# A change to a kernel

A Trainium2 kernel in Tile. Each change is traced through the code before it is run; then its result is given, and at the end why.

## The inputs

The reference program's inputs, by name, type and shape:

~~~text
x: float32 [2, 256, 64, 64]
L0_conv_gn_gamma: float32 [256]
L0_conv_gn_beta: float32 [256]
L0_conv_w_qkv: float32 [768, 256]
L0_conv_w_proj: float32 [256, 256]
L0_conv_b_proj: float32 [256]
L1_conv_W: float32 [256, 4]
L1_conv_b: float32 [256]
L2_conv_w1: float32 [64, 256]
L2_conv_bn1_g: float32 [64]
L2_conv_bn1_b: float32 [64]
L2_conv_bn1_m: float32 [64]
L2_conv_bn1_v: float32 [64]
L2_conv_woff: float32 [27, 64, 3, 3]
L2_conv_boff: float32 [27]
L2_conv_w2: float32 [64, 64, 3, 3]
L2_conv_dcn_b: float32 [64]
L2_conv_bn2_g: float32 [64]
L2_conv_bn2_b: float32 [64]
L2_conv_bn2_m: float32 [64]
L2_conv_bn2_v: float32 [64]
L2_conv_w3: float32 [256, 64]
L2_conv_bn3_g: float32 [256]
L2_conv_bn3_b: float32 [256]
L2_conv_bn3_m: float32 [256]
L2_conv_bn3_v: float32 [256]
L3_conv_gn1_g: float32 [256]
L3_conv_gn1_b: float32 [256]
L3_conv_dw1: float32 [256, 1, 7, 7]
L3_conv_pw1: float32 [18, 256, 1, 1]
L3_conv_pwb1: float32 [18]
L3_conv_w1: float32 [256, 256, 3, 3]
L3_conv_b1: float32 [256]
L3_conv_gn2_g: float32 [256]
L3_conv_gn2_b: float32 [256]
L3_conv_dw2: float32 [256, 1, 7, 7]
L3_conv_pw2: float32 [18, 256, 1, 1]
L3_conv_pwb2: float32 [18]
L3_conv_w2: float32 [256, 256, 3, 3]
L3_conv_b2: float32 [256]
~~~

## The kernel

This version passes the check below. Parts that the changes do not touch are left out, as marked.

~~~python
import heapq
import itertools
from collections import deque
from contextlib import ExitStack
import concourse.bass as bass
import concourse.tile as tile
from concourse import mybir
from concourse.bass_utils import run_bass_kernel_spmd
from concourse.masks import make_identity
F32 = mybir.dt.float32
BF16 = mybir.dt.bfloat16
I32 = mybir.dt.int32
# ... lines 13 to 15 left out
PSUM = bass.MemoryType.PSUM
DRAM = bass.MemoryType.DRAM
P = 128
B, C, H, W = 2, 256, 64, 64
HW = H * W
NB = HW // 512
CM = 64
K2 = 9
EPS = 1e-5
DWK = 7
EARLY = 2
GH, GW = H + 1, W + 2
# ... lines 28 to 30 left out
V_GN_G, V_GN_B, V_CB = (26, 32), (28, 34), (30, 36)
V_COLS = 38
class Bank:
# ... lines 34 to 38 left out
    def later(self, f):
        if self.put_off:
            self.late.append(f)
        else:
            f()
# ... lines 44 to 46 left out
class Net:
    def __init__(self, ctx, tc, a, out):
        self.tc, self.nc, self.a, self.out = tc, tc.nc, a, out
        nc = self.nc
        const = ctx.enter_context(tc.tile_pool(name="const", bufs=1))
        self.small = ctx.enter_context(tc.tile_pool(name="small", bufs=2))
        dram = ctx.enter_context(tc.tile_pool(name="dram", bufs=1, space=DRAM))
# ... lines 54 to 57 left out
        self.sel = const.tile([P, 32], F32, name="sel")
        self.shift = const.tile([P, DWK, 32], F32, name="shift")
        self.later = [(self.sel, a["sel"]), (self.shift, a["shift"])]
        self.img2, self.img3, self.x2d = [], [], []
        self.xn_d, self.xa_d = [], []
        for b in range(B):
            self.img2.append(dram.tile([GH * GW, 2 * CM], F32, name=f"img2_{b}"))
            self.img3.append(dram.tile([GH * GW, 2 * C], F32, name=f"img3_{b}"))
            self.x2d.append(dram.tile([C, HW], F32, name=f"x2d_{b}"))
            self.xn_d.append(dram.tile([C, HW], F32, name=f"xn_{b}"))
            self.xa_d.append(dram.tile([C, HW], F32, name=f"xa_{b}"))
# ... lines 69 to 142 left out
    def attention(self, bott):
        tc, nc, a = self.tc, self.nc, self.a
        with ExitStack() as ctx:
            wp = ctx.enter_context(tc.tile_pool(name="att_w", bufs=1))
            xp = ctx.enter_context(tc.tile_pool(name="att_x", bufs=4))
            qp = ctx.enter_context(tc.tile_pool(name="att_q", bufs=2))
            kp = ctx.enter_context(tc.tile_pool(name="att_k", bufs=5))
            vp = ctx.enter_context(tc.tile_pool(name="att_v", bufs=6))
            ep = ctx.enter_context(tc.tile_pool(name="att_e", bufs=4))
            etp = ctx.enter_context(tc.tile_pool(name="att_et", bufs=2))
            work = ctx.enter_context(tc.tile_pool(name="att_work", bufs=2))
            one = ctx.enter_context(tc.tile_pool(name="att_one", bufs=1))
            bt = bott.pools(ctx)
            psc = ctx.enter_context(tc.tile_pool(name="att_sc", bufs=2, space=PSUM))
# ... lines 157 to 160 left out
            def rows(t):
# ... lines 162 to 214 left out
            def make_q(u, i, x, dst):
# ... lines 216 to 225 left out
                def copy():
                    nc.scalar.mul(t, dst, 64**-0.5)
                    for j in range(2):
                        nc.sync.dma_start(s[halves[j], :], t[halves[1 - j], :])
# ... lines 230 to 256 left out
            def position_term(i):
                pt = psc.tile([P, 2, 512], F32, name="sc")
# ... lines 259 to 271 left out
            def begin():
# ... lines 273 to 279 left out
                xs = {}
# ... lines 281 to 283 left out
                for c in range(4):
# ... lines 285 to 289 left out
                    k[0].append(kp.tile([P, 2, 512], F32, name="k"))
# ... lines 291 to 295 left out
                    v[0].append(vp.tile([P, 8, P], F32, name="v"))
# ... lines 297 to 316 left out
            last = len(units) * per_unit
# ... lines 318 to 357 left out
            class Block:
# ... lines 359 to 400 left out
                def spread(self):
                    pt = ps([P, 512])[:64, :P]
# ... lines 403 to 408 left out
                    for h in range(2):
                        src = d[8 * h : 8 * h + 8].rearrange("(c t) q -> c (t q)", t=2)
# ... lines 411 to 426 left out
                def fetch(self):
# ... lines 428 to 430 left out
                    if hp == 0:
                        src = rows(Block.pos_d)[:, :, 512 * i : 512 * i + 512]
                        self.pos = one.tile([P, 2, 512], F32, name="pos")
                        nc.sync.dma_start(self.pos, src)
                def project(self, ob):
# ... lines 436 to 452 left out
                    if ob == 1:
                        nc.sync.dma_start(
                            rows(self.xa_d[b])[:, :, 512 * i : 512 * i + 512], self.res
                        )
                def second_layer(self):
                    bott.first(units[self.u][0], self.i // 2, self.res, bt, ps)
# ... lines 459 to 484 left out
            def exponentials(n, s):
# ... lines 486 to 488 left out
                nc.scalar.activation(
                    e.rearrange("p j n -> p (j n)"), s, AF.Exp,
                    bias=blk.low[:, g, c : c + 1], accum_out=blk.sum[:, g, c : c + 1],
                )
                return e
            def turn(e):
                out = [ptp.tile([P, 8, 64], F32, name="tt") for _ in range(2)]
                for m in range(8):
                    for half, pt in zip(halves, out):
                        nc.tensor.transpose(
                            pt[:, m, :],
# ... lines 500 to 503 left out
            def keep(n, pts, engine):
# ... lines 505 to 507 left out
                for j, pt in enumerate(pts):
                    at = P * t + 64 * j
                    dst = ets[n // 4][:, :, h, at : at + 64]
                    if j and (u < 2 or h == 0 or t):
                        if engine == "DVE":
                            nc.vector.tensor_copy(dst, pt)
                    elif engine == "ACT":
                        nc.scalar.copy(dst, pt)
            def attend(n):
                j, part = divmod(n, 4)
                u, i, c, _, _ = parts(4 * j)
                if part == 0:
                    now["av"] = pav.tile([P, 256], F32, name="av")
                for m in (2 * part, 2 * part + 1):
                    for h in range(2):
                        nc.tensor.matmul(
                            now["av"][halves[h], :],
                            lhsT=v[u][c][:, m, halves[h]],
                            rhs=ets[j][:, m, h, :],
                            start=(m == 0),
                            stop=(m == 7),
                        )
                if part == 3:
# ... lines 531 to 536 stand in the diff
            nc.gpsimd.memset(share, 0.0)
            ets, now = {}, {}
            back = []
            def background(count):
                for g in list(back):
                    while count:
                        r = next(g, None)
                        if r is None:
                            back.remove(g)
                            break
                        if not r:
                            break
# ... lines 549 to 553 left out
            while n < last + 4 or back or more or any(own.values()):
                u, d = divmod(n, per_unit)
                if d == 0 and u < len(units):
                    plan_unit(u)
                    if u == 0:
                        back.append(prepare(1))
                    if u == 1:
                        back.append(bott.before(0, bt, ps))
                    if u == 2:
                        back.append(first_batch())
                    if u == 3:
                        back.insert(0, bott.before(1, bt, ps))
                        back.append(self.early_samples(bott, bt, held, xp, vp, kp, ps))
                def small(at):
                    steps = own.pop(at, ())
# ... lines 569 to 572 left out
                if n - 1 in pts:
                    p = pts.pop(n - 1)
# ... lines 575 to 577 left out
                sc = [scores(m) for m in (n + 2, n + 3) if m < last]
                for m in range(len(sc)):
                    lowest(n + 2 + m, sc[m])
                if n < last:
                    p = turn(e.pop(n))
                    keep(n, p, "DVE")
                if sc:
                    e[n + 2] = exponentials(n + 2, sc[0])
                if n < last:
                    keep(n, p, "ACT")
                small(n)
                if 4 <= n < last + 4:
                    attend(n - 4)
                    attend(n - 3)
                small(n + 1)
                if n < last:
                    pts[n + 1] = turn(e.pop(n + 1))
                if sc:
# ... lines 596 to 602 stand in the diff
        nc = self.nc
        p = pool.tile([P, 4, K2, 2], F32, name="pos")
        off = pt[:, :, 0 : 2 * K2].rearrange("p j (k t) -> p j k t", t=2)
        nc.vector.tensor_tensor(p, off, base[:, 4 * i : 4 * i + 4], ALU.add)
        if mask:
            mk = pool.tile([P, 4, K2], F32, name="mask")
            nc.vector.tensor_scalar_max(mk, pt[:, :, 2 * K2 : 3 * K2], -87.0)
        yield False
        if mask:
            nc.scalar.activation(mk, mk, AF.Exp, scale=-1.0)
        nc.vector.tensor_scalar(p, p, float(H), -1.0, ALU.min, ALU.max)
        whole = pool.tile([P, 4, K2, 2], I32, name="whole")
        nc.vector.tensor_copy(whole, p)
        yield True
        f = pool.tile([P, 4, K2, 2], F32, name="floor")
        nc.vector.tensor_copy(f, whole)
        g = pool.tile([P, 4, K2, 2], F32, name="above")
        nc.vector.tensor_tensor(g, f, p, ALU.is_gt)
        yield False
        nc.vector.tensor_tensor(f, f, g, ALU.subtract)
        nc.vector.tensor_scalar_min(f, f, float(H - 1))
        w = pool.tile([P, 2, 4, K2, 2], F32, name="wt")
        nc.vector.tensor_tensor(w[:, 1], p, f, ALU.subtract)
        yield False
        nc.vector.tensor_scalar(w[:, 0], w[:, 1], -1.0, 1.0, ALU.mult, ALU.add)
        at = pool.tile([P, 4, K2], F32, name="at")
        nc.vector.scalar_tensor_tensor(
            at, f[:, :, :, 0], float(GW), f[:, :, :, 1], ALU.mult, ALU.add
        )
        nc.vector.tensor_scalar_add(idx, at, float(GW + 1))
        yield True
        if mask:
            nc.vector.tensor_scalar_add(mk, mk, 1.0)
            nc.vector.reciprocal(mk, mk)
            yield False
            for s in range(2):
                nc.vector.tensor_mul(w[:, s, :, :, 1], w[:, s, :, :, 1], mk)
            yield False
        for s in range(4):
            nc.vector.tensor_mul(w4[:, :, :, s], w[:, s % 2, :, :, 0], w[:, s // 2, :, :, 1])
        yield True
    def filters(self, wf, cb, dw, pw):
        T = DWK * DWK
        self.nc.vector.tensor_tensor(
            wf,
            dw[:, cb].unsqueeze(2).to_broadcast([P, T, 2 * K2]),
            pw[:, cb].unsqueeze(1).to_broadcast([P, T, 2 * K2]),
            ALU.mult,
        )
    def offsets(self, i, srcs, wt, bias, base, idx, w4, pool, wide, ps, odp=None, y0=0, later=lambda f: f()):
        nc, half, size = self.nc, DWK // 2, DWK
        m = size * 2 * K2
        pd = ps([P, 512])
        order = [half] + [t for t in range(size) if t != half]
        n = 0
        for s, src in enumerate(srcs):
            for t in order:
                y = 8 * i + t - half
                r0, r1 = max(0, -y), min(8, H - y)
                nc.tensor.matmul(
                    pd[:m, r0 * W : r1 * W],
                    lhsT=wt(s, t),
                    rhs=src[:, (y + r0 - y0) * W : (y + r1 - y0) * W],
# ... lines 666 to 670 left out
        later(
            lambda: nc.scalar.copy(
                wide[:m, :, half : half + W], pd[:m].rearrange("p (r w) -> p r w", w=W)
# ... lines 674 to 677 left out
        sums = pz.rearrange("p (r w) -> p r w", w=W)
        for t in range(size):
            g = t % 4
            nc.tensor.matmul(
                sums[32 * g : 32 * g + 32],
                lhsT=self.shift[:m, t, :],
                rhs=wide[:m, :, t : t + W],
# ... lines 685 to 688 left out
        od = odp() if odp else pool.tile([P, 512], F32, name="od")
        later(lambda: nc.scalar.activation(od, pz, AF.Identity, bias=bias))
        yield
        pt = ps([P, 4, 32])
        for j in range(4):
            nc.tensor.matmul(
                pt[:, j, :], lhsT=od[:, j * P : (j + 1) * P], rhs=self.sel, start=True, stop=True
            )
        yield "bank"
        for _ in self.corners(i, pt, False, base, idx, w4, pool):
            yield
    def gather(self, dst, img, idx):
        self.nc.gpsimd.indirect_dma_start(
            out=dst,
            out_offset=None,
            in_=img,
            in_offset=bass.IndirectOffsetOnAxis(ap=idx, axis=0),
        )
    class Bottleneck:
        GROUPS = [(0, 1), (2, 3), (4, 5), (6, 7), (8,)]
        CORNERS = NB + EARLY + 1
        def __init__(self, ctx, net):
            self.net = net
            nc, a, tc = net.nc, net.a, net.tc
# ... lines 713 to 718 stand in the diff
            self.woff = wp.tile([CM, K2, 32], F32, name="woff")
            self.w2 = wp.tile([P, 5, CM], F32, name="w2")
            self.w3 = wp.tile([CM, C], F32, name="w3")
            self.gmask = wp.tile([P, P], F32, name="gmask3")
            self.base = wp.tile([P, HW // P, K2, 2], F32, name="base")
            net.later += [
                (self.w1, a["bw1"]),
                (self.woff, a["woff"]),
                (self.w2[:, 0:4, :], a["bw2"][0:512].rearrange("(c p) o -> p c o", p=P)),
                (self.w2[0:64, 4, :], a["bw2"][512:576]),
                (self.w3, a["bw3"]),
                (self.gmask, a["gmask"][:, 1, :]),
                (self.base, a["base"]),
            ]
            self.stats = {}
            self.boff = wp.tile([P, 1], F32, name="boff")
            nc.vector.memset(self.boff, 0.0)
            nc.vector.tensor_copy(self.boff[32:64], net.vec[0:32, V_BOFF : V_BOFF + 1])
            self.od = wp.tile([P, 512], F32, name="bod")
            nc.gpsimd.memset(self.od, 0.0)
# ... lines 739 to 747 stand in the diff
            self.net.nc.sync.dma_start(
                t, src.rearrange("(cb p) n -> p cb n", p=P)[:, :, 512 * i : 512 * i + 512]
            )
            return t
        def first(self, b, i, x, pools, ps):
            net, nc, h = self.net, self.net.nc, self.h
            s, t = net.bn_s, net.bn_t
            def rows(i):
                if (b, i) not in h:
                    h[b, i] = pools["h"].tile([CM, 10 * W], F32, name="h")
                return h[b, i]
# ... lines 759 to 768 left out
            where = [(rows(i), 1, 0, 4), (rows(i), 5, 4, 4)]
            if i > 0:
                where.append((rows(i - 1), 9, 0, 1))
            if i < NB - 1:
                where.append((rows(i + 1), 0, 7, 1))
            def copy():
                for dst, r, r0, n in where:
                    p = slice(0, CM) if r0 < 4 else slice(CM, P)
                    r0 %= 4
                    nc.scalar.activation(
                        dst[:, r * W : (r + n) * W], pc[p, r0 * W : (r0 + n) * W], AF.Relu,
                        scale=s[p, 0:1], bias=t[p, 0:1],
                    )
            ps.later(copy)
            self.blocks[b] = i + 1
        def before(self, b, pools, ps):
            net, nc = self.net, self.net.nc
            work, h = pools["work"], self.h
            img = net.img2[b].rearrange("(y x) (s c) -> y x s c", x=GW, c=CM)
            def image(i):
                pt = ps([P, 4, CM])
                for j in range(4):
                    nc.tensor.transpose(
                        pt[:, j, :], h[b, i][:, W + j * P : W + j * P + P], net.ident[:CM, :CM]
                    )
                t = work.tile([P, 4, CM], F32, name="imgt")
                nc.vector.tensor_copy(t, pt)
                for r in range(2):
                    for s in range(2):
                        y0 = 8 * i + r + 1 - s
# ... lines 799 to 857 stand in the diff
            steps = []
            for i in range(NB):
                for g in range(5):
                    for j in range(4) if g < 4 else (0, 2):
                        steps.append((i, g, (j,) if g < 4 else (j, j + 1)))
            fours = {}
            def gather(n):
                if n < len(steps):
                    i, g, js = steps[n]
                    fours[n] = pools["g"].tile([P, 2, 4, CM], F32, name="bfour")
                    for m, (j, k) in enumerate((j, k) for j in js for k in self.GROUPS[g]):
                        net.gather(fours[n][:, m].rearrange("p s c -> p (s c)"), net.img2[b], self.idx[b, i][:, j, k : k + 1])
            def weigh(n):
                i, g, js = steps[n]
                four, ks = fours.pop(n), self.GROUPS[g]
                w = self.w4[b, i]
                w = w[:, js[0], ks[0] : ks[0] + 2, :] if g < 4 else w[:, js[0] : js[0] + 2, ks[0], :]
                nc.vector.tensor_tensor(
                    four, four, w.unsqueeze(3).to_broadcast([P, 2, 4, CM]), ALU.mult
                )
                return four
            def add(n, four, sampled):
                i, g, js = steps[n]
                engine = (nc.gpsimd, nc.vector)[b]
                sm = pools["s"].tile([P, 2, CM], F32, name="bsmp")
                engine.tensor_add(four[:, :, 0:2, :], four[:, :, 0:2, :], four[:, :, 2:4, :])
                engine.tensor_add(sm, four[:, :, 0, :], four[:, :, 1, :])
                if g < 4:
                    sampled.append(sm.rearrange("p n f -> p (n f)"))
                else:
                    sampled.extend(sm[:, m, :] for m in range(2))
            def transpose(g, sampled):
                n = CM * len(self.GROUPS[g])
                pt = ps([P, 512])
                for j, sm in enumerate(sampled):
                    nc.tensor.transpose(pt[:n, j * P : (j + 1) * P], sm[:, :n], net.ident)
                st = pools["t"].tile([P, 512], F32, name="bst")
                ps.later(lambda: nc.scalar.copy(st[:n], pt[:n]))
                return st
            def second(sts):
                out = ps([P, 256])
                for g, st in enumerate(sts):
# ... lines 900 to 908 left out
                h2 = pools["t"].tile([P, 512], F32, name="bst")[:CM]
                def copy():
                    for j in range(2):
                        p = slice(CM * j, CM * j + CM)
                        nc.scalar.activation(
                            h2[:, 256 * j : 256 * j + 256], out[p], AF.Relu,
                            scale=s[p, 1:2], bias=t[p, 1:2],
                        )
                ps.later(copy)
# ... lines 918 to 926 left out
            def fourth(i, ob, x):
                xs = x[:, ob, :]
                nc.vector.tensor_scalar(xs, xs, t[:, 2 + ob : 3 + ob], 0.0, ALU.add, ALU.max)
                nc.vector.bn_stats(self.stats[b][:, ob, i, :], xs)
            while b not in self.done:
                yield False
            self.stats[b] = net.norm_stats()
            ahead = self.ahead
            for n in range(ahead):
                gather(n)
                yield "a"
            sampled, todo, order = [], [], itertools.count()
            def later(n, f):
                heapq.heappush(todo, (n, next(order), f))
            for n, (i, g, js) in enumerate(steps):
# ... lines 942 to 945 left out
                four = weigh(n)
                yield "b"
                add(n, four, sampled)
# ... lines 949 to 953 left out
                later(n + 2, lambda g=g, sm=sampled, sts=sts: sts.append(transpose(g, sm)))
                sampled = []
                if g == 4:
                    del self.idx[b, i]
                    later(n + 3, lambda sts=sts, h2=h2: h2.append(second(sts)))
                    for ob in range(2):
                        def out(i=i, ob=ob, x=x):
                            fourth(i, ob, x)
                            if ob == 1:
                                dst = net.x2d[b].rearrange("(cb p) n -> p cb n", p=P)
                                nc.sync.dma_start(dst[:, :, 512 * i : 512 * i + 512], x)
                        later(
                            n + 5 + 2 * ob, lambda i=i, ob=ob, x=x, h2=h2: third(i, ob, h2[0], x)
                        )
                        later(n + 6 + 2 * ob, out)
            while todo:
                heapq.heappop(todo)[2]()
                yield "any"
    def early_image(self, bott, pools, ps):
        nc, x2d = self.nc, self.x2d[0]
        sc, sh = self.norm_scale(bott.stats[0], bott.gmask, V_GN_G[0], V_GN_B[0], ps)
        yield True
        v = self.img3[0].rearrange("(y x) (s c) -> y x s c", x=GW, c=C)
        ahead = bott.block(pools["x"], x2d, 0)
        for i in range(NB):
            x = ahead
            if i < NB - 1:
                ahead = bott.block(pools["x"], x2d, i + 1)
            for cb in range(2):
                nc.scalar.activation(
                    x[:, cb, :], x[:, cb, :], AF.Relu,
                    scale=sc[:, cb : cb + 1], bias=sh[:, cb : cb + 1],
                )
            dst = self.xn_d[0].rearrange("(cb p) n -> p cb n", p=P)
            nc.sync.dma_start(dst[:, :, 512 * i : 512 * i + 512], x)
            yield True
            for g in range(2):
                pt = ps([P, 2, C])
                for j in range(2):
                    px = (2 * g + j) * P
                    for cb in range(2):
                        nc.tensor.transpose(
                            pt[:, j, cb * P : cb * P + P], x[:, cb, px : px + P], self.ident
                        )
                t = pools["g"].tile([P, 2, 4, CM], F32, name="bfour")
                t = t.rearrange("p j s c -> p j (s c)")
                nc.vector.tensor_copy(t, pt)
                for r in range(2):
                    for s in range(2):
                        y0 = 8 * i + 4 * g + r + 1 - s
                        dst = v[y0 : y0 + 3 : 2, 1 : W + 1, s, :].rearrange("j x c -> x j c")
                        nc.sync.dma_start(dst, t[64 * r : 64 * r + 64])
                yield True
    def early_samples(self, bott, pools, held, xp, vp, kp, ps):
        nc, a = self.nc, self.a
        T, half = DWK * DWK, DWK // 2
        xs = [vp.tile([P, 8, P], F32, name="v").rearrange("p m c -> p (m c)") for _ in range(2)]
        src = self.xn_d[0].rearrange("(cb p) n -> p cb n", p=P)
        def rows(i):
            return max(0, 8 * i - half), min(H, 8 * i + 8 + half)
        def load(i):
            y0, y1 = rows(i)
            for cb in range(2):
                nc.sync.dma_start(xs[cb][:, : (y1 - y0) * W], src[:, cb, y0 * W : y1 * W])
        xbs = [xp.tile([P, 2, 512], F32, name="xb") for _ in range(4)]
        held.append(xbs.pop())
        t = pools["t"].tile([P, 512], F32, name="bst")
        dw = t[:, : 2 * T].rearrange("p (c t) -> p c t", c=2)
        pw = t[:, 2 * T : 2 * T + 4 * K2].rearrange("p (c o) -> p c o", c=2)
# ... lines 1023 to 1048 stand in the diff
            idx = bott.corner.tile([P, 4, K2], I32, name="bidx")
            w4 = self.early[i] = bott.corner.tile([P, 4, K2, 4], F32, name="bw4")
            steps = self.offsets(
                i, xs,
                lambda s, row: wf[s][:, DWK * row : DWK * row + DWK, :].rearrange(
                    "p t o -> p (t o)"
                ),
                self.vec[:, V_PWB : V_PWB + 1],
                bott.base, idx, w4, pools["work"], wide, ps,
                odp=lambda: pools["t"].tile([P, 512], F32, name="bst"), y0=rows(i)[0],
                later=ps.later,
            )
            mine = False
            for done in steps:
                if done == "bank":
                    continue
                while bott.lock and not mine:
                    yield False
                bott.lock = mine = True
                yield True
# ... lines 1069 to 1074 stand in the diff
    def deform(self, bott):
        tc, nc, a = self.tc, self.nc, self.a
        with ExitStack() as ctx:
            gp = ctx.enter_context(tc.tile_pool(name="df_g", bufs=10))
# ... lines 1079 to 1085 stand in the diff
            ptp = ctx.enter_context(tc.tile_pool(name="df_pt", bufs=2, space=PSUM))
            pop = ctx.enter_context(tc.tile_pool(name="df_po", bufs=1, space=PSUM))
            T = DWK * DWK
            ps = Bank(pmisc)
            def pd(shape):
                return pdw.tile(shape, F32, name="pd")
            x, stats = {}, dict(bott.stats)
            def load(b, src, pool):
                x[b] = pool.tile([P, 2, HW], F32, name=f"x{b}")
                src = src.rearrange("(cb p) n -> p cb n", p=P)
                for i in range(4):
                    cols = slice(1024 * i, 1024 * i + 1024)
                    queue = (nc.gpsimd, nc.sync)[b]
                    queue.dma_start(x[b][:, :, cols], src[:, :, cols])
            base = bott.base
            def offset_weights(l):
# ... lines 1102 to 1104 left out
                pw = wp.tile([P, 2, 2 * K2], F32, name="pw")
# ... lines 1106 to 1108 left out
                self.wf = wp.tile([P, 2, T, 2 * K2], F32, name="wf")
                for cb in range(2):
                    self.filters(self.wf[:, cb], cb, dw, pw)
                    yield
            wc = {}
            def conv_weight(l, k):
                src = a["dcw"][l].rearrange("(c p) o -> p c o", p=P)
                wc[k] = wp.tile([P, 2, C], F32, name=f"wc{k}")
                queue = (nc.gpsimd, nc.sync)[l]
                queue.dma_start(wc[k], src[:, 2 * k : 2 * k + 2, :])
            def image(b, l):
                if l == 0:
                    load(b, self.x2d[b], ctx.enter_context(tc.tile_pool(name="df_x1", bufs=1)))
                sc, sh = yield from self.norm_steps(
                    stats[b], bott.gmask, V_GN_G[l], V_GN_B[l], ps
                )
                yield
                v = self.img3[b].rearrange("(y x) (s c) -> y x s c", x=GW, c=C)
                for i in range(NB):
                    for cb in range(2):
                        xs = x[b][:, cb, 512 * i : 512 * i + 512]
                        nc.scalar.activation(
                            xs, xs, AF.Relu, scale=sc[:, cb : cb + 1], bias=sh[:, cb : cb + 1]
                        )
                        yield
                    t = work.tile([P, 4, C], F32, name="imgt")
                    for g in range(2):
                        pt = ps([P, 2, C])
                        for j in range(2):
                            px = (4 * i + g * 2 + j) * P
                            for cb in range(2):
                                nc.tensor.transpose(
                                    pt[:, j, cb * P : cb * P + P],
# ... lines 1142 to 1145 left out
                        nc.vector.tensor_copy(t[:, g * 2 : g * 2 + 2, :], pt)
                        if g == 1:
                            for r in range(2):
                                for s in range(2):
                                    y0 = 8 * i + r + 1 - s
                                    dst = v[y0 : y0 + 7 : 2, 1 : W + 1, s, :]
                                    nc.sync.dma_start(
                                        dst.rearrange("j x c -> x j c"),
# ... lines 1154 to 1156 left out
            IMAGE = 4 + 6 * NB + 1
            corners = {(0, 0, i): (None, w4) for i, w4 in self.early.items()}
            def offsets(b, l):
                if b == 0:
                    yield from offset_weights(l)
                wf = self.wf
                for i in range(EARLY if (b, l) == (0, 0) else 0, NB):
                    idx = cp.tile([P, 4, K2], I32, name="didx")
                    w4 = cp.tile([P, 4, K2, 4], F32, name="dw4")
                    corners[b, l, i] = idx, w4
                    yield from self.offsets(
                        i,
                        [x[b][:, cb, :] for cb in range(2)],
                        lambda s, row: wf[:, s, DWK * row : DWK * row + DWK, :].rearrange(
                            "p t o -> p (t o)"
                        ),
                        self.vec[:, V_PWB + l : V_PWB + l + 1],
                        base, idx, w4, work, ods[i % 2], pd,
                    )
# ... lines 1176 to 1183 left out
            fours, smps, pts, sts, outs, ress = {}, {}, {}, {}, {}, {}
# ... lines 1185 to 1188 left out
            def gather(s):
                if s < ALL:
                    n, i, k, j = parts(s)
                    b, l = layers[n]
                    fours[s] = gp.tile([P, 4, C], F32, name="four")
                    four = fours[s].rearrange("p s c -> p (s c)")
                    if n == 0 and i < EARLY:
                        queue = nc.gpsimd if s < AHEAD else nc.sync
                        m = 4 * k + j
                        queue.dma_start(four, self.samp_d[i][m * P : m * P + P, :])
                        return
                    idx = corners[b, l, i][0]
                    self.gather(four, self.img3[b], idx[:, j, k : k + 1])
            def weight(s, c):
                n, i, k, j = parts(s)
                w4 = corners[(*layers[n], i)][1]
                return w4[:, j, k, c : c + 1]
            def first(s):
                if s < ALL:
                    smps[s] = sp.tile([P, C], F32, name="smp")
                    nc.scalar.mul(smps[s], fours[s][:, 0], weight(s, 0))
            def others(s):
                if s < ALL:
                    four = fours.pop(s)
                    for c in range(1, 4):
                        nc.vector.scalar_tensor_tensor(
                            smps[s], four[:, c], weight(s, c), smps[s], ALU.mult, ALU.add
                        )
            def turn(s):
                if 0 <= s < ALL:
                    u, j = divmod(s, 4)
                    if j == 0:
                        pts[u] = ptp.tile([P, 2, 512], F32, name="pt")
                    smp = smps.pop(s)
# ... lines 1223 to 1228 left out
            def evacuate(u):
                if 0 <= 4 * u < ALL:
                    sts[u] = tp.tile([P, 2, 512], F32, name="st")
                    nc.scalar.copy(sts[u], pts.pop(u))
            def product(u, q, s):
                if not 0 <= 4 * u < ALL:
                    return
                n, i, k, _ = parts(4 * u)
                ob, c = divmod(q, 2)
                if k == 0 and c == 0:
                    outs[ob] = pop.tile([P, 512], F32, name=f"out{ob}")
                nc.tensor.matmul(
# ... lines 1241 to 1244 left out
                    stop=(k == K2 - 1 and c == 1),
                )
                if q == 3:
                    del sts[u]
                    if n == 1 and i == NB - 1:
                        conv_weight(1, k)
                if k == K2 - 1 and c == 1:
                    finish(n, i, ob, s)
            def finish(n, i, ob, s):
                b, l = layers[n]
                out = outs[ob]
                cols = slice(512 * i, 512 * i + 512)
                rows = slice(ob * P, ob * P + P)
                bias = self.vec[:, V_CB[l] + ob : V_CB[l] + ob + 1]
                if l == 0:
                    xs = x[b][:, ob, cols]
                    def first_layer():
                        nc.scalar.activation(xs, out, AF.Identity, bias=bias)
                    due.setdefault(s + 1, []).append(first_layer)
                    due.setdefault(s + 3, []).append(
                        lambda: nc.vector.bn_stats(stats[b][:, ob, i, :], xs)
                    )
                else:
                    res = work.tile([P, 512], F32, name="res")
                    nc.sync.dma_start(res, self.x2d[b][rows, cols])
                    def second_layer():
                        nc.vector.scalar_tensor_tensor(res, out, bias, res, ALU.add, ALU.add)
                        nc.sync.dma_start(self.out[b, rows, cols], res)
                    due.setdefault(s + 2, []).append(second_layer)
            class Side:
                def __init__(self, start, rate, steps, more=lambda s: 0):
                    self.start, self.rate, self.steps, self.count = start, rate, steps, 0
                    self.more = more
                def follow(self, s):
                    while self.steps and self.count < self.rate * (s - self.start) + self.more(s):
                        self.count += 1
                        try:
                            next(self.steps)
                        except StopIteration:
# ... lines 1284 to 1290 stand in the diff
            conv_weight(0, AHEAD)
            begun = offsets(0, 0)
            next(begun)
# ... lines 1294 to 1299 stand in the diff
            for s in range(ALL + 12):
                n = s // LAYER
                if s == LAYER:
                    stats[1] = self.norm_stats()
                gather(s + AHEAD)
                first(s + 1)
                others(s)
                if (s - 6) % 4 == 0:
                    evacuate((s - 6) // 4)
                product(*divmod(s - 7, 4), s)
# ... lines 1310 to 1315 stand in the diff
                        seconds = None
                        stats[1] = bott.stats[1]
                        inner.close()
                        images.append(Side(s, 0.9, image(*layers[1])))
                if s % LAYER == LAYER // 2 and 1 <= n < len(layers) - 1:
                    images.append(
                        Side(s, IMAGE / (LAYER // 2 - LEAD - 12), image(*layers[n + 1]))
                    )
                if s % LAYER == LAYER - LEAD - 8 and n + 1 < len(layers):
                    for o in images + offs:
                        for _ in o.steps or ():
                            pass
                    images, offs = [], []
                    offs.append(Side(s, OFFS / BLOCK, offsets(*layers[n + 1])))
                for o in images + offs:
                    o.follow(s)
    def run(self):
        with ExitStack() as ctx:
            bott = self.Bottleneck(ctx, self)
            engines = mybir.EngineType
            ctx.enter_context(
# ... lines 1337 to 1340 left out
            self.attention(bott)
            self.deform(bott)
def _layout(i):
# ... lines 1344 to 1351 left out
    for s in ("v", "g", "m", "b"):
        vec += [f"L2_conv_bn{n}_{s}" for n in (1, 2, 3)]
# ... lines 1354 to 1364 left out
    arrays = {
# ... lines 1366 to 1371 left out
        "woff": padded(i["L2_conv_woff"].reshape(27, CM, K2).transpose(1, 2, 0)),
# ... lines 1373 to 1375 left out
        "pw": np.stack(
            [blocks(i[f"L3_conv_pw{n}"].reshape(2 * K2, C).T) for n in (1, 2)]
# ... lines 1378 to 1384 left out
    row = one[:, None, None] - 2 * K2 * np.arange(DWK)[None, :, None]
    arrays["shift"] = ((row == np.arange(32)) & (row < 2 * K2)).astype(np.float32)
    arrays["sel"] = (one[:, None] % 32 == np.arange(32)[None, :]).astype(np.float32)
    tap = np.arange(K2)
    pixel = np.arange(HW // P)[None, :] * P + one[:, None]
    arrays["base"] = np.stack(
        [
            (pixel // W)[:, :, None] + tap // 3 - 1,
            (pixel % W)[:, :, None] + tap % 3 - 1,
# ... lines 1394 to 1416 left out
~~~

## The check

Each version is built for the chip and then run in the instruction-level simulator with its race detector on. The run must end, and the outputs must be finite and agree with the reference within bounds. A version can fail by a data race, a semaphore race, a deadlock, NaN or inf, wrong values, a read of memory that it has not written, or a refusal by the build. The simulator fills memory that was never written with NaN and refuses most reads of bytes that still belong to an earlier tile. Tile gives a tile its slot at its first write; tiles of one tag take their slots in the order in which the code first writes them, while other ready work may be reordered; a deadlock over slots is found when the kernel is built.

## Change 1, to the kernel above

~~~diff
--- before.py
+++ after.py
@@ -531,6 +531,7 @@
                     blocks[j // 4].product(c, now["av"])
                     del ets[j]
             def first_batch():
+                yield from bott.last(0, bt, ps)
                 yield from bott.conv(0, bt, ps)
                 yield from self.early_image(bott, bt, ps)
             share = one.tile([P, 64], F32, name="share")
@@ -596,7 +597,7 @@
                     e[n + 3] = exponentials(n + 3, sc[1])
                 if u or n % 8 == 0:
                     background(1)
-                for _ in range(1 + (n % 16 in (10, 14))):
+                for _ in range(1 + (n % 16 in (10, 12, 14))):
                     more = self.sample()
                 n += 2
     def corners(self, i, pt, mask, base, idx, w4, pool):
@@ -713,6 +714,10 @@
             wp = ctx.enter_context(tc.tile_pool(name="bt_w", bufs=1))
             self.corner = ctx.enter_context(tc.tile_pool(name="bt_c", bufs=self.CORNERS))
             self.idx, self.w4 = {}, {}
+            self.kept = {
+                n: ctx.enter_context(tc.tile_pool(name=f"bt_{n}", bufs=bufs))
+                for n, bufs in (("h", 3), ("work", 1))
+            }
             self.lock = False
             self.h, self.blocks, self.done = {}, [0] * B, set()
             self.w1 = wp.tile([P, 2, CM], F32, name="w1")
@@ -739,9 +744,9 @@
         def pools(self, ctx, gathers=5):
             self.ahead = gathers - 1
             tc = self.net.tc
-            return {
+            return self.kept | {
                 n: ctx.enter_context(tc.tile_pool(name=f"bt_{n}", bufs=bufs))
-                for n, bufs in (("g", gathers), ("s", 8), ("t", 6), ("h", 3), ("x", 2), ("work", 1))
+                for n, bufs in (("g", gathers), ("s", 8), ("t", 6), ("x", 2))
             }
         def block(self, pool, src, i):
             t = pool.tile([P, 2, 512], F32, name="bx")
@@ -799,59 +804,62 @@
                         dst = img[y0 : y0 + 7 : 2, 1 : W + 1, s, :].rearrange("j x c -> x j c")
                         queue = nc.scalar if b == 1 and i == NB - 1 and s else nc.sync
                         queue.dma_start(dst, t[64 * r : 64 * r + 64, :, :])
-            def offsets(i):
-                pd = ps([P, 512])
-                src = h.pop((b, i))
-                for n, t in enumerate((1, 0, 2)):
-                    y = 8 * i + t - 1
-                    r0, r1 = max(0, -y), min(8, H - y)
-                    nc.tensor.matmul(
-                        pd[:96, r0 * W : r1 * W],
-                        lhsT=self.woff[:, 3 * t : 3 * t + 3, :].rearrange("p t o -> p (t o)"),
-                        rhs=src[:, (t + r0) * W : (t + r1) * W],
-                        start=(n == 0),
-                        stop=(n == 2),
-                    )
-                rows, view = (v.rearrange("p (r w) -> p r w", w=W) for v in (pd, self.od))
-                def copy(ts):
-                    for t in ts:
-                        d = t - 1
-                        c0, c1 = max(0, -d), min(W, W - d)
-                        g = slice(32 * t, 32 * t + 32)
-                        dst, src = view[g, :, c0:c1], rows[g, :, c0 + d : c1 + d]
-                        if t == 2:
-                            nc.vector.tensor_scalar_add(dst, src, self.boff[g])
-                        else:
-                            nc.scalar.activation(dst, src, AF.Identity, bias=self.boff[g])
-                copy((2,))
-                ps.later(lambda: copy((0, 1)))
-                yield "any"
-                for _ in range((1, 6)[b]):
-                    yield False
-                while self.lock or len(self.idx) == self.CORNERS:
-                    yield False
-                self.lock = True
-                pt = ps([P, 4, 32])
-                for j in range(4):
-                    nc.tensor.matmul(
-                        pt[:, j, :], lhsT=self.od[:96, j * P : (j + 1) * P], rhs=net.sel[:96],
-                        start=True, stop=True,
-                    )
-                idx = self.idx[b, i] = self.corner.tile([P, 4, K2], I32, name="bidx")
-                w4 = self.w4[b, i] = self.corner.tile([P, 4, K2, 4], F32, name="bw4")
-                for _ in net.corners(i, pt, True, self.base, idx, w4, work):
-                    yield "any"
-                self.lock = False
             for i in range(NB):
                 while self.blocks[b] <= i:
                     yield False
                 yield False
                 image(i)
                 yield "any"
-                if i > 0:
-                    yield from offsets(i - 1)
-            yield from offsets(NB - 1)
+                if 0 < i < NB - 1:
+                    yield from self.offsets(b, i - 1, pools, ps)
             self.done.add(b)
+        def last(self, b, pools, ps):
+            for i in (NB - 2, NB - 1):
+                yield from self.offsets(b, i, pools, ps)
+        def offsets(self, b, i, pools, ps):
+            net, nc, h, work = self.net, self.net.nc, self.h, pools["work"]
+            pd = ps([P, 512])
+            src = h.pop((b, i))
+            for n, t in enumerate((1, 0, 2)):
+                y = 8 * i + t - 1
+                r0, r1 = max(0, -y), min(8, H - y)
+                nc.tensor.matmul(
+                    pd[:96, r0 * W : r1 * W],
+                    lhsT=self.woff[:, 3 * t : 3 * t + 3, :].rearrange("p t o -> p (t o)"),
+                    rhs=src[:, (t + r0) * W : (t + r1) * W],
+                    start=(n == 0),
+                    stop=(n == 2),
+                )
+            rows, view = (v.rearrange("p (r w) -> p r w", w=W) for v in (pd, self.od))
+            def copy(ts):
+                for t in ts:
+                    d = t - 1
+                    c0, c1 = max(0, -d), min(W, W - d)
+                    g = slice(32 * t, 32 * t + 32)
+                    dst, src = view[g, :, c0:c1], rows[g, :, c0 + d : c1 + d]
+                    if t == 2:
+                        nc.vector.tensor_scalar_add(dst, src, self.boff[g])
+                    else:
+                        nc.scalar.activation(dst, src, AF.Identity, bias=self.boff[g])
+            copy((2,))
+            ps.later(lambda: copy((0, 1)))
+            yield "any"
+            for _ in range((1, 6)[b] if i < NB - 2 else 1):
+                yield False
+            while self.lock or len(self.idx) == self.CORNERS:
+                yield False
+            self.lock = True
+            pt = ps([P, 4, 32])
+            for j in range(4):
+                nc.tensor.matmul(
+                    pt[:, j, :], lhsT=self.od[:96, j * P : (j + 1) * P], rhs=net.sel[:96],
+                    start=True, stop=True,
+                )
+            idx = self.idx[b, i] = self.corner.tile([P, 4, K2], I32, name="bidx")
+            w4 = self.w4[b, i] = self.corner.tile([P, 4, K2, 4], F32, name="bw4")
+            for _ in net.corners(i, pt, True, self.base, idx, w4, work):
+                yield "any"
+            self.lock = False
         def conv(self, b, pools, ps):
             net, nc = self.net, self.net.nc
             s, t = net.bn_s, net.bn_t
@@ -1023,26 +1031,29 @@
         nc.sync.dma_start(dw, a["dw"][0])
         nc.sync.dma_start(pw, a["pw"][0])
         load(0)
-        wide = kp.tile([P, 2, 512], F32, name="k").rearrange("p u n -> p (u n)")
-        wide = wide[:, : 8 * (W + DWK - 1)].rearrange("p (r w) -> p r w", w=W + DWK - 1)
+        border = kp.tile([P, 2, 512], F32, name="k").rearrange("p u n -> p (u n)")
+        wide = border[:, : 8 * (W + DWK - 1)].rearrange("p (r w) -> p r w", w=W + DWK - 1)
         nc.gpsimd.memset(wide, 0.0)
         yield True
-        wf = []
+        wf, whole = [], xs + [border]
         for cb in range(2):
             t = pools["x"].tile([P, 2, 512], F32, name="bx").rearrange("p u n -> p (u n)")
+            whole.append(t)
             wf.append(t[:, : T * 2 * K2].rearrange("p (t o) -> p t o", o=2 * K2))
             self.filters(wf[cb], cb, dw, pw)
             yield True
-        fours = deque(x.rearrange("p u n -> p (u n)") for x in xbs)
+        free = deque(x.rearrange("p u n -> p (u n)") for x in xbs)
         gathers, stores = deque(), deque()
         def gather():
-            if len(stores) == 2 or not gathers and stores:
-                nc.sync.dma_start(*stores.popleft())
+            if len(stores) > 1 and len(free) < 3 or not gathers and stores:
+                dst, four = stores.popleft()
+                nc.sync.dma_start(dst, four)
+                free.append(four)
             if gathers:
                 dst, idx = gathers.popleft()
-                fours.rotate(1)
-                self.gather(fours[0], self.img3[0], idx)
-                stores.append((dst, fours[0]))
+                four = free.popleft()
+                self.gather(four, self.img3[0], idx)
+                stores.append((dst, four))
             return gathers or stores
         self.sample = gather
         for i in range(EARLY):
@@ -1069,6 +1080,8 @@
             bott.lock = False
             if i + 1 < EARLY:
                 load(i + 1)
+            if i + 1 == EARLY:
+                free.extend(whole)
             for m in range(4 * K2):
                 k, j = divmod(m, 4)
                 gathers.append((self.samp_d[i][m * P : m * P + P, :], idx[:, j, k : k + 1]))
@@ -1079,7 +1092,7 @@
             wp = ctx.enter_context(tc.tile_pool(name="df_w", bufs=1))
             work = ctx.enter_context(tc.tile_pool(name="df_work", bufs=2))
             cp = ctx.enter_context(tc.tile_pool(name="df_c", bufs=4))
-            sp = ctx.enter_context(tc.tile_pool(name="df_s", bufs=8))
+            sp = ctx.enter_context(tc.tile_pool(name="df_s", bufs=5))
             tp = ctx.enter_context(tc.tile_pool(name="df_t", bufs=2))
             pmisc = ctx.enter_context(tc.tile_pool(name="df_pm", bufs=1, space=PSUM))
             pdw = ctx.enter_context(tc.tile_pool(name="df_pd", bufs=1, space=PSUM))
@@ -1284,7 +1297,7 @@
                             self.steps = None
             OFFS = 24
             inner = ExitStack()
-            second = bott.conv(1, bott.pools(inner, 9), ps)
+            second = bott.conv(1, bott.pools(inner, 8), ps)
             for s in range(AHEAD):
                 gather(s)
                 conv_weight(0, s)
@@ -1294,6 +1307,7 @@
             load(0, self.xn_d[0], wp)
             offs = [Side(EARLY * BLOCK - LEAD - 6, OFFS / BLOCK, begun)]
             first(0)
+            last = Side(0, 1, bott.last(1, bott.kept, ps))
             seconds = Side(0, 0.9, second, lambda s: 2.5 * min(s, EARLY * BLOCK))
             stats[0] = self.norm_stats()
             images = []
@@ -1310,6 +1324,7 @@
                 turn(s - 2)
                 for f in due.pop(s, ()):
                     f()
+                last.follow(s)
                 if seconds:
                     seconds.follow(s)
                     if not seconds.steps:
~~~

### Trace

1. The diff in order, without judgement.
   - `first_batch`: `yield from bott.last(0, bt, ps)` is put before `conv(0)`.
   - Sampling: one more `self.sample()` where n % 16 is 12.
   - `Bottleneck.__init__`: pools `bt_h` (3 slots) and `bt_work` (1) become long-lived in `self.kept`; `pools` merges them in.
   - `before`: nested `offsets` becomes a method, called only for blocks 0 to NB-3 = 5. New `last` does blocks 6 and 7.
   - `early_samples`: the deque `free` replaces a rotation of three buffers; `xs`, `border` and the two `bx` tiles join later.
   - `deform`: `df_s` 8 to 5, gathers 9 to 8, new Side `last` for batch 1.

2. Sampling buffers. Each of `whole` must hold one gather row of 4·C = 1024... for `img3`, a row pair entry is 2·C wide, and the passing buffers `xbs` are [P, 2, 512], 1024 floats. `v` is 8·128 = 1024, `k` and `bx` are 2·512 = 1024. Shapes agree. `free.extend(whole)` stands at `if i + 1 == EARLY`, after the last `offsets` steps have issued their reads of `xs`, `wf` and `wide`, so program order puts the gathers behind those reads and Tile's WAR tracking orders them.
   Can `free.popleft()` find it empty? With three buffers and `len(stores) > 1 and len(free) < 3`: trip 1 leaves 2 free and 1 store; trip 2 leaves 1 and 2; trip 3 stores one, free becomes 2, then takes one. It never empties. With nine, stores wait until free drops below 3, and each trip then returns one before taking one. Closed by `free.append(four)`.

3. Batch 1 in `deform`. `last` pops `h[1, 6]` and `h[1, 7]` after `attention` has returned. Its tiles are in `bt_h`, entered on the outer context, so they survive. `before(1)` was in `back`, and the loop condition `or back` drains it first. Corner slots: `CORNERS = NB + EARLY + 1` = 11; batch 1 needs 8 and the early blocks 2, which is 10, so the wait on `len(self.idx) == self.CORNERS` opens. Here `last` is followed once per s, about 11 steps a block, and block 6 of `conv(1)` needs its indices only after 6·18 = 108 gathers. A `Side` at 0.9 plus 2.5 per s must be compared: it takes at most 3.4 steps per s, two yields per gather step, so step 104 (first gather of block 6 is n = 108, less ahead 7, so weigh 101) needs over 200 yields, about s = 60. `last` ends near s = 24. This closes.

4. Space. `kept` adds h (3·640·4 = 7680 bytes) and work tiles after `inner.close()`; `df_s` gives back 3·1024 bytes and the gather pool one 8 KiB slot while it is open. The remaining pools are partly left out, so the total cannot be formed.

5. Batch 0. Who writes `h[0, 6]` and `h[0, 7]` before `last(0)` reads them? `first(b, i)` writes rows 1 to 8 of block i, row 9 of block i-1 by `where.append((rows(i - 1), 9, 0, 1))` and row 0 of block i+1. So row 9 of `h[0, 6]` exists only after `first(0, 7)`, called from `second_layer` of unit 1's last block.
   In the old code `offsets(6)` stood after `while self.blocks[b] <= i: yield False` with i = 7. In the new code neither `last` nor `offsets` has such a wait. `while b not in self.done: yield False` stands in `conv`, which follows `last`.

6. Does the order in `back` supply the wait? At `u == 1` `before(0)` is appended; at `u == 2` `first_batch()` behind it. `background(1)` runs `for g in list(back)` and on `if not r: break` leaves the inner loop with `count` still 1, then takes the next generator. A False from `before(0)` therefore advances `first_batch` in the same call. The list order is no barrier.

7. Is `before(0)` still live at the first trip of unit 2? The last n of unit 1 is 2·per_unit - 1. `attend(n - 4)` and `attend(n - 3)` reach it only at n = 2·per_unit + 2. So its product, its projection and `first(0, 7)` all come after `first_batch` was appended. Until then `self.blocks[0]` is at most 7, and `before(0)` cannot pass its test for i = 7. It is alive for certain.

8. By hand near that point. `blocks[j // 4].product(c, ...)` with four c gives 16 n per block; `self.i // 2` names the 512-column piece, so a piece comes every 32 n, 16 trips of two n. `background(1)` is called on each trip for u ≥ 1.
   After `first(0, 6)`, `before(0)` needs: call 1 the plain `yield False`; call 2 `image(6)`, "any"; call 3 `offsets(0, 5)`, "any"; call 4 its one False; calls 5 to 12 the eight yields of `corners` with the mask; call 13 reaches i = 7. `first(0, 7)` comes about 16 trips after `first(0, 6)`, so call 13 and a few more land in `while self.blocks[b] <= i: yield False` with blocks = 7. The last such waits lie at n ≥ 2·per_unit, since `first(0, 7)` is later than that. The exact delay of `second_layer` and the lines after `if not r: break` are left out; they move the counts, not the handing on.

9. The first such False starts `first_batch`, then `last(0)`, then `offsets(0, 6)`. `src = h.pop((b, i))` succeeds, as `first(0, 5)` created the tile. For t = 2: y = 8·6 + 1 = 49, r0 = 0, r1 = min(8, 15) = 8, so `rhs=src[:, (t + r0) * W : (t + r1) * W]` is columns 128 to 640, rows 2 to 9. Row 9, columns 576 to 640, has no writer yet in program order. Tile orders traced accesses; it cannot order this read after a write that is traced later. Those bytes are unwritten in this tile, and with three slots rotating they hold an earlier h tile's data.
   Later `first(0, 7)` calls `rows(6)`, finds no `(0, 6)` and makes a new tile, so row 9 goes elsewhere and never reaches the read tile.

10. Could a backlog in `before(0)` save it? If it were behind so that blocks was 8 whenever it yields False, only the plain `yield False` before `image(7)` would hand on, and `h[0, 6]` would be complete. But a backlog also exposes others: a hand-over at the plain False before `image(6)` pops the tile that `h[b, i]` there then looks up; one at call 4, inside `offsets(0, 5)`, rewrites `self.od` before block 5's `sel` product reads it. Only a narrow alignment passes.

11. Ranking. First met is the PE reading row 9 of `h[0, 6]` before any write, by step 9, under the pacing that the printed counts give. Wrong values through `self.od` or a failed lookup belong to other pacings. Sampling buffers and batch 1 closed; space stays open. The forecast is a read of memory not written for this tile.

Verdict before the run: it reads memory that it has not written, or goes out of bounds (chance of passing: 14 in 100).

### Result

The version read memory that it had not written, or went out of bounds.

~~~text
RuntimeError: Attempt to read data for sbuf tensor h_16440 (id: 1046) accessed memory that's potentially conflicting with
  - h_13083 (line 762, 
~~~

## Trying a fix

Step 9 found it: `last(0)` reads rows that `first(0, 7)` has yet to write. The message fits: line 762 creates the `h` tiles, and `h_16440` meets bytes of `h_13083`; the rest is cut. `last` must wait for `self.done`, which covers both callers.

~~~diff
--- before.py
+++ after.py
@@ -815,4 +815,6 @@
             self.done.add(b)
         def last(self, b, pools, ps):
+            while b not in self.done:
+                yield False
             for i in (NB - 2, NB - 1):
                 yield from self.offsets(b, i, pools, ps)
~~~

`before(0)` enters `self.done` only after `image(7)`, hence after `first(0, 7)`, so both tiles are whole when popped and nothing else uses `self.od`. In `deform` batch 1 is already done and the wait falls through. Corner tiles need 10 of 11 slots. The open risks are the space total of `kept` in `deform`, the left-out lines of `background`, and the pacing of the sampling buffers, none of which the failed run reached for certain. Chance of passing: 80 in 100.

The patched version passed the check.

The run bears out the missing wait, on a simulator and not on a chip. The patch cures the fault and gives up only `last(0)` starting too early; no other place needs it. Two phrases of the forecast go too far. "nothing else uses `self.od`" holds only for `before(0)`: batch 1's `offsets` writes it too, from `before(1)`, which joins `back` only at `u == 3`. "none of which the failed run reached" is wrong, since the space total is met at the build, which that run had finished.

## Why change 1 failed

The rule is in the code: for every block but the first and the last, `offsets(b, i)` reads all ten rows of `h[b, i]`, and row 9 is written only by `first(b, i + 1)`.

Before the change, block 6's offsets ran inside `before`, after `while self.blocks[b] <= i` had ended for i = 7.

A chip would be harmed: stale row 9 goes into block 6's offsets. That was not run on a chip.

The trace in hindsight. Steps 5 to 9 decided it, with step 9 naming the read. The message names no blocks, so block 6 is likely rather than shown.

Step 2, "With nine": 3 buffers left of `xbs` plus 5 in `whole` make 8.

Step 3, "about 11 steps a block": one "any", one False and eight yields of `corners` make 10, so `last` ends at s = 21, not "near s = 24". Its "step 104" should be step 101, which issues gather 108.

Step 4, "one 8 KiB slot": `bfour` is 2·4·64·4 = 2048 bytes, so 2 KiB.

Step 8's pacing rested on left-out lines. The simulator's message shows that the build finished, which settles step 4's space doubt. The patched version, with the same pools, passed and so bears out sampling and batch 1. The `self.od` and lookup faults of step 10 are removed by the same wait.

To carry over. When work is moved out of a generator that waited for its inputs into a sibling generator run by the same scheduler, check that the wait moved too: a position later in the list is no order if a False hands the turn on.
